# A change to a kernel

A Trainium2 kernel in raw Bass. Each change is traced through the code before it is run; then its result is given, and at the end why.

## The inputs

From the reference program:

~~~python
kernel_name = 'mk_adaln_d1_jaxref_r8_1b26e7'
~~~

The reference program's inputs, by name, type and shape:

~~~text
L0_attn_x: float32 [8, 1024, 128]
L0_attn_ln1_w: float32 [6, 128]
L0_attn_ln1_b: float32 [6, 128]
L0_attn_wq: float32 [6, 128, 128]
L0_attn_wk: float32 [6, 128, 128]
L0_attn_wv: float32 [6, 128, 128]
L0_attn_wo: float32 [6, 128, 128]
L0_attn_bo: float32 [6, 128]
L0_attn_ln2_w: float32 [6, 128]
L0_attn_ln2_b: float32 [6, 128]
L0_attn_w1: float32 [6, 128, 512]
L0_attn_w2: float32 [6, 512, 128]
L0_ffn_w_gate: float32 [352, 128]
L0_ffn_w_up: float32 [352, 128]
L0_ffn_w_down: float32 [128, 352]
L0_c: float32 [8, 128]
L0_wmod: float32 [128, 768]
~~~

## The kernel

This version passes the check below. Parts that the changes do not touch are left out, as marked.

~~~python
from contextlib import ExitStack
import numpy as np
import concourse.bass as bass
from concourse import mybir
F32 = mybir.dt.float32
F16 = mybir.dt.float16
I32 = mybir.dt.int32
ALU = mybir.AluOpType
ACT = mybir.ActivationFunctionType
AX = mybir.AxisListType
P = 128
LN_EPS = 1e-5
# ... lines 13 to 22 left out
def adaln_block(nc, x, ln1_w, ln1_b, wq, wk, wv, wo, bo, ln2_w, ln2_b, w1, w2,
                w_gate, w_up, w_down, cond, wmod, out):
    B, SEQ, D = x.shape
# ... lines 26 to 48 left out
    with ctx:
# ... lines 50 to 53 left out
        def after(eng, semaphore, value):
            if not (isinstance(value, int) and value <= 0):
                eng.wait_ge(semaphore, value)
# ... lines 57 to 140 left out
        front_hat_ready, front_scaled, front_ready = (sem(n) for n in ("front_hat_ready", "front_scaled", "front_ready"))
# ... lines 142 to 166 left out
        f_x_scales, f_h_scales = sem("f_x_scales"), sem("f_h_scales")
        f_x_n_ready, f_x_exponent, f_x_magic, f_x_lifted, f_x_round, f_x_q_ready, f_x_turned, f_x_q_t_ready = (
            sem(n) for n in ("f_x_n_ready", "f_x_exponent", "f_x_magic", "f_x_lifted", "f_x_round", "f_x_q_ready",
                             "f_x_turned", "f_x_q_t_ready"))
        f_gate_done, f_up_done, f_act_ready, f_up_ready = (
            sem(n) for n in ("f_gate_done", "f_up_done", "f_act_ready", "f_up_ready"))
        f_hid_ready, f_hid_n_ready, f_scale_kept, f_hid_exponent, f_hid_magic, f_hid_lifted, f_hid_round, f_hid_q_ready = (
            sem(n) for n in ("f_hid_ready", "f_hid_n_ready", "f_scale_kept", "f_hid_exponent", "f_hid_magic",
                             "f_hid_lifted", "f_hid_round", "f_hid_q_ready"))
        f_hid_turned, f_hid_q_t_ready = sem("f_hid_turned"), sem("f_hid_q_t_ready")
        f_down_done, f_scaled, f_out_ready, f_stored = (
            sem(n) for n in ("f_down_done", "f_scaled", "f_out_ready", "f_stored"))
        x_rows = x.rearrange("b (p t) d -> b p (t d)", t=T)
        out_rows = out.rearrange("b (p t) d -> b p (t d)", t=T)
        block = ctx.enter_context(nc.Block())
        @block.sync
        def _(sp):
            sp.dma_start(cond_s[:, 0:D], cond).then_inc(cond_loaded, 16)
            sp.dma_start(wmod_s, wmod).then_inc(wmod_loaded, 16)
            for n, rows in enumerate((ln1_w, ln1_b, ln2_w, ln2_b)):
                sp.dma_start(ln_rows[n * DEPTH:(n + 1) * DEPTH, :], rows).then_inc(ln_loaded, 16)
            for b in range(2):
                sp.dma_start(x_in[:, b * W:(b + 1) * W], x_rows[b]).then_inc(x_loaded[b], 16)
            sp.dma_start(stage[0].rearrange("p (l k) -> p l k", l=DEPTH), w1.rearrange("l f h -> f l h")).then_inc(stage_loaded, 16)
            for l in range(DEPTH):
                sp.dma_start(stage[1][:, l * HID:(l + 1) * HID].rearrange("p (c o) -> p c o", c=HC),
                             w2[l].rearrange("(c p) o -> p c o", p=P)).then_inc(stage_loaded, 16)
            bo_src = bo.rearrange("l o -> (l o)").rearrange("(a k) -> a k", a=1)
            sp.dma_start(bo_rows[:, :], bo_src.to_broadcast((P, DEPTH * D))).then_inc(bo_loaded, 16)
            def load_layer(l):
                after(sp, k_done, l * B)
                sp.dma_start(wk_s[:, :], wk[bass.ds(l, 1)].rearrange("l f o -> f (l o)")).then_inc(wk_ready, 16)
                after(sp, q_done, l * B)
                sp.dma_start(wq_s[:, :], wq[bass.ds(l, 1)].rearrange("l f o -> f (l o)")).then_inc(wq_ready, 16)
                after(sp, ctx_done, l * B)
                sp.dma_start(wv_s[:, :], wv[bass.ds(l, 1)].rearrange("l f o -> f (l o)")).then_inc(wv_ready, 16)
                after(sp, ctx_o_done, l * B)
                sp.dma_start(wo_s[:, :], wo[bass.ds(l, 1)].rearrange("l f o -> f (l o)")).then_inc(wo_ready, 16)
            def load_x(b):
                return sp.dma_start(x_in[:, bass.ds((b % 2) * W, W)], x_rows[bass.ds(b, 1)].rearrange("b p k -> p (b k)"))
            load_layer(0)
            sp.wait_ge(front_ready, 1)
            load_x(2).then_inc(x_rest_loaded, 16)
            for b in range(3, B):
                sp.wait_ge(x_rest_loaded, 16 * (b - 2))
                sp.wait_ge(front_ready, b - 1)
                load_x(b).then_inc(x_rest_loaded, 16)
            with sp.Fori(1, DEPTH) as l:
                load_layer(l)
            sp.wait_ge(front_ready, B)
            load_x(0).then_inc(x_back_loaded, 16)
            sp.wait_ge(x_back_loaded, 16)
            load_x(1).then_inc(x_back_loaded, 16)
            sp.wait_ge(attn_done, ITEMS)
            for n, wt in enumerate((w_gate, w_up)):
                c0 = n * IC * D
                sp.dma_start(f_w[:, c0:c0 + (IC - 1) * D].rearrange("p (c k) -> p c k", k=D),
                             wt[0:(IC - 1) * P, :].rearrange("(c p) k -> p c k", p=P)).then_inc(f_w_loaded, 16)
                sp.dma_start(f_w[0:REST, c0 + (IC - 1) * D:c0 + IC * D], wt[(IC - 1) * P:INNER, :]).then_inc(f_w_loaded, 16)
            sp.dma_start(f_w[:, 2 * IC * D:WCOLS], w_down).then_inc(f_w_loaded, 16)
            def store(b):
                sp.wait_ge(f_out_ready, 2 * b + 2)
                sp.dma_start(out_rows[bass.ds(b, 1)].rearrange("b p k -> p (b k)"),
                             x_all[:, bass.ds(b * W, W)]).then_inc(f_stored, 16)
            for b in range(2, B):
                sp.wait_ge(x_back_loaded, 16 * b)
                sp.wait_ge(f_x1_ready, 2 * (b - 1))
                load_x(b).then_inc(x_back_loaded, 16)
                if b >= 4:
                    store(b - 4)
            for b in range(B - 4, B):
                store(b)
            sp.wait_ge(f_stored, 16 * B)
        LAG = 5
        def phases(emit, engine):
            for v in range(B):
                emit(v, range(0, min(v, LAG) + 1))
            with engine.Fori(B, ITEMS) as v:
                emit(v, range(0, LAG + 1))
        def drain(emit, n):
            emit(ITEMS + n, range(n + 1, LAG + 1))
        def ffn_phases(emit, engine, first):
            for v in range(first, LAG + 1):
                emit(v, range(0, v + 1))
            with engine.Fori(LAG + 1, UNITS) as v:
                emit(v, range(0, LAG + 1))
            for v in range(UNITS, UNITS + LAG):
                emit(v, range(v - UNITS + 1, LAG + 1))
        @block.tensor
        def _(pe):
            pe.wait_ge(identity_ready, 1)
# ... lines 258 to 275 left out
            def prepare_bounds():
                pe.wait_ge(bounds_ready, 1)
                nc.tensor.transpose(mlp[0][0:KINDS, 0:P], bounds[:, :], identity[:, :]).then_inc(bounds_turned, 1)
            def prepare_downs():
                pe.wait_ge(downs_ready, 1)
                nc.tensor.matmul(mlp[1][:, 0:KINDS], down_rows[:, P:2 * P], identity[0:KINDS, 0:KINDS],
                                 start=True, stop=True).then_inc(downs_done, 1)
# ... lines 283 to 334 left out
            def turn_norm2(i):
                pe.wait_ge(norm2_ready, i + 1)
                if isinstance(i, int) and i == 0:
                    pe.wait_ge(mod_out_copied, B)
                else:
                    pe.wait_ge(hidden_copied, PIECES * i)
                for t in range(T):
                    last = nc.tensor.transpose(tile(ring_pair, t), tile(norm2, t), identity[:, :])
                last.then_inc(t2_done, 1)
            def first_mlp(i, n):
                h, c = n // HC, n % HC
                hi, lo = (w[:, bass.ds((i // B) * HID + c * P, P)] for w in (w1_hi, w1_lo))
                rows_hi, rows_lo = (a[:, h * HALF:(h + 1) * HALF] for a in (norm2_hi, norm2_lo))
                pe.wait_ge(weights_ready, DEPTH)
                if n == 0:
                    pe.wait_ge(norm2_t_ready, i + 1)
                after(pe, hidden_copied, PIECES * i + n - 1)
                nc.tensor.matmul(ring[n % 2], hi, rows_hi, start=True, stop=False)
                nc.tensor.matmul(ring[n % 2], lo, rows_hi, start=False, stop=False)
                pe.wait_ge(weights_ready, DEPTH)
                pe.wait_ge(norm2_lo_ready, i + 1)
                nc.tensor.matmul(ring[n % 2], hi, rows_lo, start=False, stop=True).then_inc(hidden_done, 1)
            def second_mlp(i, t):
                h = t // TH
                o = mlp[h][:, (t % TH) * D:(t % TH + 1) * D]
                if t % TH == 0:
                    pe.wait_ge(weights_ready, 2 * DEPTH)
                    pe.wait_ge(hidden_lo_ready, 2 * i + h + 1)
                    after(pe, x_ready, 2 * (i - 1) + h + 1)
                for c in range(HC):
                    hi, lo = (w[:, bass.ds((i // B) * HID + c * D, D)] for w in (w2_hi, w2_lo))
                    rows_hi, rows_lo = (a[:, c * W + t * D:c * W + (t + 1) * D] for a in (hidden_hi, hidden_lo))
                    nc.tensor.matmul(o, rows_hi, hi, start=(c == 0), stop=False)
                    nc.tensor.matmul(o, rows_hi, lo, start=False, stop=False)
                    last = nc.tensor.matmul(o, rows_lo, hi, start=False, stop=(c == HC - 1))
                if t % TH == TH - 1:
                    last.then_inc(mlp_done, 1)
            def emit(v, stages):
                ahead, attention, norm, first, second, late = (n in stages for n in range(LAG + 1))
                a, n, f, s = v - 1, v - 2, v - 3, v - 4
                if second: second_mlp(s, 0)
                if attention: product_q(a)
                if second: second_mlp(s, 1)
                if first: first_mlp(f, 0)
                if attention: turn_k(a)
# ... lines 380 to 391 stand in the diff
                if attention: context(a)
                if attention: turn_q(a)
                if first: first_mlp(f, 6)
                if attention: context_out(a)
                if first: first_mlp(f, 7)
                if attention: attend(a)
                if second: second_mlp(s, 5)
                if ahead: turn_norm1(v)
                if norm: turn_norm2(n)
# ... lines 401 to 408 stand in the diff
            pe.wait_ge(f_w_steps, W_STEPS)
            for n in range(2):
                for c in range(IC):
                    rows = P if c < IC - 1 else REST
                    last = nc.tensor.transpose(S0[:, n * HALF + c * P:n * HALF + c * P + rows],
                                               f_w_q[0:rows, (n * IC + c) * D:(n * IC + c + 1) * D], identity[0:rows, 0:rows])
                last.then_inc(f_w_turned, 1)
            for c in range(IC):
                rows = P if c < IC - 1 else REST
                last = nc.tensor.transpose(S1[0:rows, c * D:(c + 1) * D],
                                           f_w_q[:, 2 * IC * D + c * P:2 * IC * D + c * P + rows], identity[:, :])
            last.then_inc(f_w_turned, 1)
            drain(emit, 3)
            pe.wait_ge(x_ready, 2 * ITEMS)
            pe.wait_ge(f_w_ready, 4)
            fwt_gate, fwt_up, fwt_down = f_wt[:, 0:INNER], f_wt[:, INNER:2 * INNER], f_wt[:, 2 * INNER:]
            def products(u, t):
                rows_t = f_x_q_t[:, t * P:(t + 1) * P]
                after(pe, f_act_ready, TH * u + t - 1)
                nc.tensor.matmul(f_gate_bank[t % 2], rows_t, fwt_gate, start=True, stop=True).then_inc(f_gate_done, 1)
                after(pe, f_up_ready, TH * u + t - 1)
                nc.tensor.matmul(f_up_bank[t % 2], rows_t, fwt_up, start=True, stop=True).then_inc(f_up_done, 1)
            def emit_ffn(v, stages):
                if 2 in stages:
                    u = v - 2
                    pe.wait_ge(f_x_q_ready, u + 1)
                    after(pe, f_x_q_t_ready, u)
                    for t in range(TH):
                        last = nc.tensor.transpose(f_x_bank[:, t * P:(t + 1) * P], f_x_q[:, t * D:(t + 1) * D], identity[:, :])
                    last.then_inc(f_x_turned, 1)
                    pe.wait_ge(f_x_q_t_ready, u + 1)
                    products(u, 0)
                if 5 in stages:
                    u = v - 5
                    pe.wait_ge(f_hid_q_ready, u + 1)
                    for t in range(TH):
                        after(pe, f_hid_q_t_ready, TH * u + t - 1)
                        for c in range(IC):
                            rows = P if c < IC - 1 else REST
                            a = t * INNER + c * P
                            last = nc.tensor.transpose(f_turn_bank[t % 2][0:rows, c * P:(c + 1) * P],
                                                       f_hid_q[:, a:a + rows], identity[:, :])
# ... lines 451 to 468 left out
        def _(act):
# ... lines 470 to 510 left out
            def second_norm_t(i):
                act.wait_ge(t2_done, i + 1)
                if isinstance(i, int) and i == 0:
# ... lines 514 to 517 left out
                act.wait_ge(scales_ready, 1)
                after(act, norm2_lo_ready, i)
                act.activation(norm2_t, ring_pair[:, :], ACT.Identity, scale=layer_col(LN2W, i // B),
                               bias=layer_col(LN2B, i // B)).then_inc(norm2_t_ready, 1)
            def copy_hidden(i, n):
                h, c = n // HC, n % HC
                act.wait_ge(hidden_done, PIECES * i + n + 1)
                if c == 0:
                    after(act, hidden_lo_ready, 2 * (i - 1) + h + 1)
                act.activation(hidden_t[:, c * W + h * HALF:c * W + (h + 1) * HALF], ring[n % 2], ACT.Copy,
                               scale=HIDDEN_DOWN).then_inc(hidden_copied, 1)
            def hidden_high(i, h):
                act.wait_ge(leaky_done, 2 * i + h + 1)
                after(act, mlp_done, 2 * (i - 1) + h + 1)
                act.activation(half_rows(hidden_hi, h), half_rows(hidden_t, h), ACT.Copy).then_inc(hidden_hi_ready, 1)
            def front_hat(b):
                for t in range(T):
                    if t == 0:
                        act.wait_ge(ln_ready, 1)
                        act.wait_ge(rstd0_ready, b + 1)
                    last = act.activation(x_all[:, bass.ds(b * W + t * D, D)], x_in[:, bass.ds((b % 2) * W + t * D, D)], ACT.Identity,
                                          scale=rstd0[:, t:t + 1], bias=nmr0[:, t:t + 1])
                last.then_inc(front_hat_ready, 1)
            def prepare_weights(n):
                act.wait_ge(scales_ready, 1)
                for l in range(DEPTH):
                    c = (n + 1) * DEPTH + l
                    act.activation((w1_hi, w2_hi)[n][:, l * HID:(l + 1) * HID], stage[n][:, l * HID:(l + 1) * HID], ACT.Copy,
                                   scale=downs[:, c:c + 1]).then_inc(weights_hi_ready, 1)
            def emit(v, stages):
                ahead, attention, norm, first, second, late = (n in stages for n in range(LAG + 1))
                a, n, f = v - 1, v - 2, v - 3
                if first: copy_hidden(f, 0)
                if attention: copy_k(a)
                if attention: exp_q(a)
                if first: copy_hidden(f, 1)
                if norm: normalise2(n, 0)
                if first: copy_hidden(f, 2)
                if first: copy_hidden(f, 3)
                if norm: normalise2(n, 1)
                if first: copy_hidden(f, 4)
                if first: copy_hidden(f, 5)
                if attention: copy_q(a)
# ... lines 561 to 574 stand in the diff
            phases(emit, act)
            drain(emit, 0)
            drain(emit, 1)
            def gate_up(u, t):
                act.wait_ge(f_gate_done, TH * u + t + 1)
                if t == 0:
                    after(act, f_hid_ready, u)
                act.activation(f_act[:, t * INNER:(t + 1) * INNER], f_gate_bank[t % 2], ACT.Silu).then_inc(f_act_ready, 1)
                act.wait_ge(f_up_done, TH * u + t + 1)
                act.activation(f_up[:, t * INNER:(t + 1) * INNER], f_up_bank[t % 2], ACT.Copy).then_inc(f_up_ready, 1)
            def emit_ffn(v, stages):
                if 2 in stages:
                    u = v - 2
                    act.wait_ge(f_x_turned, u + 1)
                    after(act, f_up_done, TH * u)
                    act.activation(f_x_q_t, f_x_bank, ACT.Copy).then_inc(f_x_q_t_ready, 1)
                    gate_up(u, 0)
                if 5 in stages:
                    u = v - 5
                    for t in range(TH):
                        act.wait_ge(f_hid_turned, TH * u + t + 1)
                        if t == 0:
                            after(act, f_down_done, u)
                        to = f_hid_q_t.rearrange("p (c k) -> p c k", c=IC)[:, :, t * P:(t + 1) * P]
                        bank = f_turn_bank[t % 2].rearrange("p (c k) -> p c k", k=P)
                        act.activation(to[:, 0:IC - 1, :], bank[:, 0:IC - 1, :], ACT.Copy)
                        act.activation(to[0:REST, IC - 1, :], bank[0:REST, IC - 1, :], ACT.Copy).then_inc(f_hid_q_t_ready, 1)
                if 2 in stages:
                    gate_up(v - 2, 1)
                if 1 in stages:
                    act.wait_ge(f_x_exponent, v)
                    act.activation(f_x_m, f_x_m, ACT.Relu, scale=ROUND_MAGIC, bias=minus_magic[:, :]).then_inc(f_x_magic, 1)
                if 2 in stages:
                    for t in range(2, TH):
                        gate_up(v - 2, t)
                if 3 in stages:
                    act.wait_ge(f_hid_exponent, v - 2)
                    act.activation(f_hid_m, f_hid_m, ACT.Relu, scale=ROUND_MAGIC, bias=minus_magic[:, :]).then_inc(f_hid_magic, 1)
                if 0 in stages:
                    for t in range(TH):
                        if t == 0:
                            act.wait_ge(scales_ready, 1)
                            act.wait_ge(f_rstd_ready, v + 1)
# ... lines 618 to 633 left out
        def _(dve):
# ... lines 635 to 645 left out
            def held(value):
                return value if isinstance(value, int) else dve.snap(value)
# ... lines 648 to 668 left out
            def front_stats(b):
                dve.wait_ge(ln_ready, 1)
                if b < 2:
                    dve.wait_ge(x_loaded[b], 16)
                else:
                    dve.wait_ge(x_rest_loaded, 16 * (b - 1))
                after(dve, rstd0_ready, b)
                bn_rows(lambda t: x_in[:, bass.ds((b % 2) * W + t * D, D)], bn0, T, bn0_done)
                sums(bn0, T, bn0_done, mean0_steps, b)
                means(mean0, T, mean0_steps, b, sign=-1)
                variances(ve0, T, mean0_steps, ve0_ready, b)
            def front_apply(b):
                for t in range(T):
                    last = nc.vector.scalar_tensor_tensor(
                        out=x_all[:, bass.ds(b * W + t * D, D)], in0=x_in[:, bass.ds(b * W + t * D, D)],
                        scalar=mean0[:, t:t + 1], in1=mod_in[:, bass.ds(b * 2 * D + D, D)],
                        op0=ALU.add, op1=ALU.mult)
                last.then_inc(centred0, 1)
                dve.wait_ge(centred0, b + 1)
                dve.wait_ge(rstd0_ready, b + 1)
                for t in range(T):
                    last = nc.vector.scalar_tensor_tensor(
                        out=x_all[:, bass.ds(b * W + t * D, D)], in0=x_all[:, bass.ds(b * W + t * D, D)],
                        scalar=rstd0[:, t:t + 1], in1=mod_in[:, bass.ds(b * 2 * D, D)], op0=ALU.mult, op1=ALU.add)
                last.then_inc(front_ready, 1)
            def bn1_rows(i):
                dve.wait_ge(ln_ready, 1)
                if isinstance(i, int) and i < B:
                    dve.wait_ge(front_ready, i + 1)
# ... lines 698 to 783 left out
            def prepare_bounds():
                sizes = ups[:, 0:2 * DEPTH]
                norm = ln_cols[:, LN2W * DEPTH:(LN2B + 1) * DEPTH]
                nc.vector.tensor_scalar(sizes, norm, -1.0, None, ALU.mult).then_inc(bound_steps, 1)
                dve.wait_ge(stage_loaded, 16 * (DEPTH + 1))
                for n in range(2):
                    nc.vector.tensor_reduce(bounds[:, (n + 1) * DEPTH:(n + 2) * DEPTH], stage[n].rearrange("p (l k) -> p l k", l=DEPTH),
                                            AX.X, ALU.max, apply_absolute_value=True).then_inc(bound_steps, 1)
                dve.wait_ge(bound_steps, 1)
                nc.vector.tensor_tensor(sizes, sizes, norm, ALU.max).then_inc(bound_steps, 1)
                dve.wait_ge(bound_steps, 4)
                nc.vector.scalar_tensor_tensor(out=bounds[:, 0:DEPTH], in0=sizes[:, 0:DEPTH], scalar=1.01 * D ** 0.5,
                                               in1=sizes[:, DEPTH:2 * DEPTH], op0=ALU.mult, op1=ALU.add).then_inc(bounds_ready, 1)
            def power_of_two(ap):
                return nc.vector.tensor_scalar(ap.bitcast(I32), ap.bitcast(I32), EXPONENT_BITS, None, ALU.bitwise_and)
            def prepare_downs():
                dve.wait_ge(bounds_turned, 1)
                nc.vector.tensor_reduce(row_bounds[:, :], mlp[0][0:KINDS, 0:P], AX.X, ALU.max).then_inc(bound_steps, 1)
                dve.wait_ge(bound_steps, 5)
                nc.vector.tensor_scalar(row_bounds[:, :], row_bounds[:, :], BOUND_FLOOR, None, ALU.max).then_inc(bound_steps, 1)
                dve.wait_ge(bound_steps, 6)
                nc.vector.tensor_copy(down_rows[:, 0:P], row_bounds[:, :].to_broadcast((KINDS, P))).then_inc(bound_steps, 1)
                dve.wait_ge(bound_steps, 7)
                nc.vector.reciprocal(down_rows[:, P:2 * P], down_rows[:, 0:P]).then_inc(bound_steps, 1)
                dve.wait_ge(bound_steps, 8)
                power_of_two(down_rows[:, P:2 * P]).then_inc(downs_ready, 1)
            def prepare_scales():
                dve.wait_ge(downs_done, 1)
                nc.vector.tensor_copy(downs[:, :], mlp[1][:, 0:KINDS]).then_inc(bound_steps, 1)
                dve.wait_ge(bound_steps, 9)
                nc.vector.reciprocal(ups[:, :], downs[:, :]).then_inc(bound_steps, 1)
                dve.wait_ge(bound_steps, 10)
                nc.vector.tensor_scalar(ups[:, :], ups[:, :], 1.5, None, ALU.mult).then_inc(bound_steps, 1)
                dve.wait_ge(bound_steps, 11)
                power_of_two(ups[:, :]).then_inc(bound_steps, 1)
                for kind in (LN2W, LN2B):
                    col = ln_cols[:, kind * DEPTH:(kind + 1) * DEPTH]
                    nc.vector.scalar_tensor_tensor(out=col, in0=col, scalar=ROW_SIZE, in1=downs[:, 0:DEPTH],
                                                   op0=ALU.mult, op1=ALU.mult).then_inc(bound_steps, 1)
                nc.vector.tensor_scalar(downs[:, DEPTH:KINDS], downs[:, DEPTH:KINDS], WEIGHT_SIZE, None, ALU.mult).then_inc(bound_steps, 1)
                dve.wait_ge(bound_steps, 12)
                nc.vector.scalar_tensor_tensor(out=mlp_up[:, :], in0=ups[:, 0:DEPTH], scalar=1.0 / (ROW_SIZE * WEIGHT_SIZE * HIDDEN_DOWN),
                                               in1=ups[:, DEPTH:2 * DEPTH], op0=ALU.mult, op1=ALU.mult).then_inc(bound_steps, 1)
                dve.wait_ge(bound_steps, 16)
                nc.vector.scalar_tensor_tensor(out=mlp_up[:, :], in0=mlp_up[:, :], scalar=1.0 / WEIGHT_SIZE,
                                               in1=ups[:, 2 * DEPTH:KINDS], op0=ALU.mult, op1=ALU.mult).then_inc(scales_ready, 1)
            def prepare_weights(n):
                hi, lo = ((w1_hi, w1_lo), (w2_hi, w2_lo))[n]
                for l in range(DEPTH):
                    c = (n + 1) * DEPTH + l
                    dve.wait_ge(weights_hi_ready, n * DEPTH + l + 1)
                    nc.vector.scalar_tensor_tensor(out=lo[:, l * HID:(l + 1) * HID], in0=stage[n][:, l * HID:(l + 1) * HID],
                                                   scalar=downs[:, c:c + 1], in1=hi[:, l * HID:(l + 1) * HID],
                                                   op0=ALU.mult, op1=ALU.subtract).then_inc(weights_ready, 1)
            def emit(v, stages):
                ahead, attention, norm, first, second, late = (n in stages for n in range(LAG + 1))
                a, n, f, s = v - 1, v - 2, v - 3, v - 4
                if norm:
                    after(dve, rstd2_ready, n)
                    variances(ve2, T, mean2_steps, ve2_ready, n)
                if late: add_mlp(v - 5, 1)
                if isinstance(v, int) and 1 <= v < B - 2:
                    front_stats(v + 2)
                if attention: max_q(a)
                if attention: inverse_k(a)
                if attention: shift_q(a)
                if ahead: bn1_rows(v)
# ... lines 851 to 873 stand in the diff
                    sums(bn2, T, bn2_done, mean2_steps, a)
                if ahead: max_k(v)
                if attention:
# ... lines 877 to 887 stand in the diff
            front_stats(0)
            dve.wait_ge(mod_in_copied, 2)
            ca = mod_in[:, :].rearrange("p (b k) -> p b k", b=B)[:, :, D:2 * D]
            nc.vector.tensor_scalar(ca, ca, 1.0, None, ALU.add).then_inc(mod_in_ready, 1)
            dve.wait_ge(mod_in_ready, 1)
            front_apply(0)
            phases(emit, dve)
            drain(emit, 0)
            def blocks(ap):
                return ap.rearrange("p (g k) -> p g k", k=FP4_BLOCK)
            def spread(ap, n):
                return ap.unsqueeze(2).to_broadcast((P, n, FP4_BLOCK))
            def block_max(src, top):
                return nc.vector.tensor_reduce(top[:, :], blocks(src), AX.X, ALU.max, apply_absolute_value=True)
            def block_scale(top, scale):
                return nc.vector.tensor_scalar(scale[:, :], top[:, :], 1.0 / FP4_MAX, FP4_TINY, ALU.mult, ALU.max)
            def block_inverse(scale, inv):
                return nc.vector.reciprocal(inv[:, :], scale[:, :])
            def block_ties(inv):
                return nc.vector.tensor_scalar(inv[:, :], inv[:, :], -TIES_DOWN, None, ALU.mult)
            def exponent(magic, value):
                return nc.vector.tensor_scalar(magic.bitcast(I32), value.bitcast(I32), EXPONENT_BITS, None, ALU.bitwise_and)
            def lift(value, magic):
                return nc.vector.scalar_tensor_tensor(out=value, in0=magic, scalar=ROUND_MAGIC, in1=value, op0=ALU.add, op1=ALU.add)
            def lower(rounded, value, magic):
                return nc.vector.scalar_tensor_tensor(out=rounded, in0=magic, scalar=ROUND_MAGIC, in1=value, op0=ALU.add,
                                                      op1=ALU.subtract)
            n_w = WCOLS // FP4_BLOCK
            dve.wait_ge(f_w_loaded, 5 * 16)
            dve.wait_ge(f_w_padded, 2)
            block_max(f_w, f_w_max).then_inc(f_w_steps, 1)
            dve.wait_ge(f_w_steps, 1)
            block_scale(f_w_max, f_w_scale).then_inc(f_w_steps, 1)
            dve.wait_ge(f_w_steps, 2)
            block_inverse(f_w_scale, f_w_inv).then_inc(f_w_steps, 1)
            dve.wait_ge(f_w_steps, 3)
            block_ties(f_w_inv).then_inc(f_w_steps, 1)
            dve.wait_ge(f_w_steps, 4)
            nc.vector.tensor_tensor(blocks(f_w_n), blocks(f_w), spread(f_w_inv[:, :], n_w), ALU.mult).then_inc(f_w_steps, 1)
            dve.wait_ge(f_w_steps, 5)
            exponent(f_w_m, f_w_n).then_inc(f_w_steps, 1)
            dve.wait_ge(f_w_steps, 6)
            nc.vector.tensor_scalar(f_w_m, f_w_m, 1.0, ROUND_MAGIC, ALU.max, ALU.mult).then_inc(f_w_steps, 1)
# ... lines 931 to 1008 left out
                if 0 in stages:
                    dve.wait_ge(f_x_scales, 4 * v + 1)
                    after(dve, f_x_q_ready, v)
                    block_scale(f_x_max, f_x_scale).then_inc(f_x_scales, 1)
                if 2 in stages:
                    u = v - 2
                    dve.wait_ge(f_h_scales, 4 * u + 2)
                    after(dve, f_hid_n_ready, u)
                    block_inverse(f_h_scale_next, f_h_inv).then_inc(f_h_scales, 1)
                if 0 in stages:
                    dve.wait_ge(f_x_scales, 4 * v + 2)
                    after(dve, f_x_n_ready, v)
                    block_inverse(f_x_scale, f_x_inv).then_inc(f_x_scales, 1)
                if 2 in stages:
                    u = v - 2
                    dve.wait_ge(f_h_scales, 4 * u + 3)
                    block_ties(f_h_inv).then_inc(f_h_scales, 1)
                if 0 in stages:
                    dve.wait_ge(f_x_scales, 4 * v + 3)
                    block_ties(f_x_inv).then_inc(f_x_scales, 1)
            drain(emit, 1)
            emit_ffn(0, range(0, 1))
            drain(emit, 2)
            emit_ffn(1, range(0, 2))
            drain(emit, 3)
            drain(emit, 4)
            ffn_phases(emit_ffn, dve, 2)
        @block.gpsimd
        def _(pool):
            pool.memset(identity[:, :], 0.0).then_inc(const_steps, 1)
            pool.memset(head_mask[:, :], 1.0).then_inc(const_steps, 1)
            pool.memset(minus_half[:, :], -0.5).then_inc(const_steps, 1)
            pool.memset(minus_magic[:, :], -ROUND_MAGIC).then_inc(const_steps, 1)
            pool.wait_ge(const_steps, 4)
            pool.affine_select(out=identity[:, :], in_=identity[:, :], compare_op=ALU.not_equal, fill=1.0, base=0,
                               pattern=[[-1, P]], channel_multiplier=1).then_inc(identity_ready, 1)
            m = head_mask[:, :].rearrange("p (h d) -> p h d", d=DH)
            pool.affine_select(out=m, in_=m, compare_op=ALU.is_ge, fill=0.0, base=0,
                               pattern=[[-DH, HEADS], [0, DH]], channel_multiplier=1).then_inc(const_steps, 1)
            pool.wait_ge(const_steps, 5)
            pool.affine_select(out=m, in_=m, compare_op=ALU.is_ge, fill=0.0, base=DH - 1,
                               pattern=[[DH, HEADS], [0, DH]], channel_multiplier=-1).then_inc(mask_ready, 1)
            def root(rstd, ve, tiles, ve_count, rstd_ready):
                return pool.tensor_tensor(rstd[:, 0:tiles], ve[:, 0:tiles], minus_half[:, 0:tiles], ALU.pow).then_inc(rstd_ready, 1)
            def front_root(b):
                pool.wait_ge(ve0_ready, b + 1)
                after(pool, front_ready, b)
                root(rstd0, ve0, T, b + 1, pow0_done)
                pool.wait_ge(pow0_done, b + 1)
                pool.tensor_tensor(nmr0[:, :], mean0[:, :], rstd0[:, :], ALU.mult).then_inc(rstd0_ready, 1)
            def front_rows(b):
                xb = x_all[:, bass.ds(b * W, W)].rearrange("p (t d) -> p t d", d=D)
                sa, ca = (mod_in[:, bass.ds(b * 2 * D + n * D, D)].unsqueeze(1).to_broadcast((P, T, D)) for n in range(2))
                pool.wait_ge(mod_in_ready, 1)
                pool.wait_ge(front_hat_ready, b - 1)
                pool.tensor_tensor(xb, xb, ca, ALU.mult).then_inc(front_scaled, 1)
                pool.wait_ge(mod_in_ready, 1)
                pool.wait_ge(front_scaled, b - 1)
                pool.tensor_tensor(xb, xb, sa, ALU.add).then_inc(front_ready, 1)
            def root1(j):
                pool.wait_ge(ve1_ready, j + 1)
                after(pool, norm1_ready, j)
                root(rstd1, ve1, T, j + 1, rstd1_ready)
            def root2(i):
                pool.wait_ge(ve2_ready, i + 1)
                after(pool, norm2_ready, i)
                root(rstd2, ve2, T, i + 1, pow2_done)
                pool.wait_ge(pow2_done, i + 1)
                pool.tensor_tensor(nmr2[:, :], mean2[:, :], rstd2[:, :], ALU.mult).then_inc(rstd2_ready, 1)
            def norm2_low(i):
                pool.wait_ge(norm2_t_ready, i + 1)
                after(pool, hidden_done, PIECES * i)
                pool.tensor_tensor(norm2_lo, norm2_t, norm2_hi, ALU.subtract).then_inc(norm2_lo_ready, 1)
            def hidden_low(i, h):
                pool.wait_ge(hidden_hi_ready, 2 * i + h + 1)
                after(pool, mlp_done, 2 * (i - 1) + h + 1)
                pool.tensor_tensor(half_rows(hidden_lo, h), half_rows(hidden_t, h), half_rows(hidden_hi, h),
                                   ALU.subtract).then_inc(hidden_lo_ready, 1)
            def normalise_q(i):
                pool.wait_ge(q_rec_ready, i + 1)
                after(pool, q_turned, i)
                pool.tensor_tensor(q_prob.rearrange("p (g d) -> p g d", d=DH), q_exp.rearrange("p (g d) -> p g d", d=DH),
                                   q_rec[:, :].unsqueeze(2).to_broadcast((P, GROUPS, DH)), ALU.mult).then_inc(q_prob_ready, 1)
            def emit(v, stages):
                ahead, attention, norm, first, second, late = (n in stages for n in range(LAG + 1))
# ... lines 1094 to 1107 stand in the diff
            pool.wait_ge(hidden_lo_ready, 2 * (ITEMS - 3) + 1)
            pool.wait_ge(attn_done, ITEMS)
            for n in range(2):
                c = (n * IC + IC - 1) * D
                pool.memset(f_w[REST:P, c:c + D], 0.0).then_inc(f_w_padded, 1)
            def blocks(ap):
                return ap.rearrange("p (g k) -> p g k", k=FP4_BLOCK)
            def spread(ap, n):
                return ap.unsqueeze(2).to_broadcast((P, n, FP4_BLOCK))
            def tiles(ap):
                return ap.rearrange("p (t d) -> p t d", d=D)
            def rows(u, n):
                return mod_out[:, bass.ds((u // 2) * 4 * D + n * D, D)].unsqueeze(1).to_broadcast((P, TH, D))
            def gate(u):
                pool.wait_ge(x_ready, 2 * (ITEMS - B) + u + 1)
                xu = x_all[:, bass.ds(u * HALF, HALF)]
                pool.tensor_tensor(tiles(f_g), tiles(xu), rows(u, 0), ALU.mult).then_inc(f_gated, 1)
                pool.wait_ge(x_back_loaded, 16 * (u // 2 + 1))
                pool.wait_ge(f_gated, u + 1)
                pool.tensor_tensor(xu, f_g, x_in[:, bass.ds((u % 4) * HALF, HALF)], ALU.add).then_inc(f_x1_ready, 1)
            def emit_ffn(v, stages):
                if 0 in stages:
                    gate(v)
                if 1 in stages:
                    u = v - 1
                    pool.wait_ge(f_x_scales, 4 * u + 4)
                    pool.tensor_tensor(blocks(f_x_n), blocks(f_h), spread(f_x_inv[:, :], TH * XB), ALU.mult).then_inc(f_x_n_ready, 1)
                if 3 in stages:
                    u = v - 3
                    pool.wait_ge(f_h_scales, 4 * u + 4)
                    after(pool, f_hid_round, u)
                    pool.tensor_tensor(blocks(f_hid_n), blocks(f_hid), spread(f_h_inv[:, :], TH * IB), ALU.mult).then_inc(f_hid_n_ready, 1)
                if 0 in stages:
                    pool.wait_ge(f_ve_ready, v + 1)
                    after(pool, f_x_hat_ready, v)
                    root(rstd0, ve0, TH, v + 1, f_pow_done)
                    pool.wait_ge(f_pow_done, v + 1)
                    pool.tensor_tensor(nmr0[:, 0:TH], mean0[:, 0:TH], rstd0[:, 0:TH], ALU.mult).then_inc(f_rstd_ready, 1)
                if 1 in stages:
                    u = v - 1
                    pool.wait_ge(f_x_round, u + 1)
                    pool.tensor_tensor(blocks(f_x_q), blocks(f_x_q), spread(f_x_scale[:, :], TH * XB), ALU.mult).then_inc(f_x_q_ready, 1)
# ... lines 1150 to 1185 left out
~~~

## The check

Each version is built for the chip and then run in the instruction-level simulator with its race detector on. The run must end, and the outputs must be finite and agree with the reference within bounds. A version can fail by a data race, a semaphore race, a deadlock, NaN or inf, wrong values, a read of memory that it has not written, or a refusal by the build. The simulator fills memory that was never written with NaN and refuses most reads of bytes that still belong to an earlier tile. The race detector takes semaphore waits and drains, with what follows from them, as order. Queue order serves between TensorE's matmuls and transposes, except in the row-tile case below; on another engine it does not order a compute instruction's write after an earlier compute instruction's read, whatever the distance. It also counts as data races, when nothing orders them, two engines on one PSUM bank and 32-partition quadrant, reads included; two matmuls from different row tiles of one tiling mode into one bank and quadrant; and two Pool instructions in which different Q7 cores both read or both write the same 16 partitions, the cores being counted from each operand's start partition. A wait on an engine's compute instruction covers its earlier compute instructions. Most reads of SBUF or PSUM bytes last written under another tensor's name are refused, padding included.

## Change 1, to the kernel above

~~~diff
--- before.py
+++ after.py
@@ -380,12 +380,14 @@
                 if first: first_mlp(f, 1)
                 if second: second_mlp(s, 2)
                 if first: first_mlp(f, 2)
+                if isinstance(v, int) and v == 2:
+                    prepare_bounds()
                 if attention: product_z(a)
-                if isinstance(v, int) and v == 1:
-                    prepare_bounds()
                 if first: first_mlp(f, 3)
                 if second: second_mlp(s, 3)
                 if attention: turn_z(a)
+                if isinstance(v, int) and v == 2:
+                    prepare_downs()
                 if first: first_mlp(f, 4)
                 if second: second_mlp(s, 4)
                 if first: first_mlp(f, 5)
@@ -401,8 +403,6 @@
                 if second: second_mlp(s, 6)
                 if ahead: product_k(v)
                 if second: second_mlp(s, 7)
-                if isinstance(v, int) and v == 1:
-                    prepare_downs()
             phases(emit, pe)
             for n in range(3):
                 drain(emit, n)
@@ -561,14 +561,12 @@
                 if first: hidden_high(f, 0)
                 if first: copy_hidden(f, 6)
                 if first: copy_hidden(f, 7)
-                if isinstance(v, int) and 1 <= v < B - 2:
-                    front_hat(v + 2)
                 if ahead: first_norm_t(v)
                 if norm: second_norm_t(n)
                 if first: hidden_high(f, 1)
                 if ahead: exp_k(v)
-                if isinstance(v, int) and v == 0:
-                    front_hat(2)
+                if isinstance(v, int) and v + 2 < B:
+                    front_hat(v + 2)
                 if isinstance(v, int) and v == 2:
                     prepare_weights(0)
                     prepare_weights(1)
@@ -851,23 +849,22 @@
                 if attention: sum_q(a)
                 if ahead: sums(bn1, T, bn1_done, mean1_steps, v)
                 if attention: inverse_q(a)
+                if isinstance(v, int) and v == 2:
+                    prepare_downs()
                 if attention: scale_z(a)
                 if ahead: means(mean1, T, mean1_steps, v)
                 if attention: affine_z(a)
                 if ahead:
                     after(dve, rstd1_ready, v)
                     variances(ve1, T, mean1_steps, ve1_ready, v)
+                if isinstance(v, int) and v == 2:
+                    prepare_scales()
                 if first: leaky(f, 0)
                 if attention: mask_context(a)
                 if second: add_mlp(s, 0)
                 if attention: bias_context(a)
                 if ahead: normalise1(v)
-                if isinstance(v, int) and v == 0:
-                    front_stats(1)
-                    front_apply(1)
                 if attention: add_attention(a)
-                if isinstance(v, int) and v == 1:
-                    prepare_downs()
                 if first: leaky(f, 1)
                 if attention:
                     bn2_rows(a)
@@ -877,11 +874,12 @@
                     after(dve, rstd2_ready, a)
                     means(mean2, T, mean2_steps, a, sign=-1)
                 if isinstance(v, int) and v == 0:
+                    front_stats(1)
+                    front_apply(1)
                     front_stats(2)
+                if isinstance(v, int) and v == 1:
                     prepare_bounds()
-                if isinstance(v, int) and v == 1:
                     prepare_gates()
-                    prepare_scales()
                 if isinstance(v, int) and v == 2:
                     prepare_weights(0)
                     prepare_weights(1)
@@ -1094,14 +1092,16 @@
                 if first: norm2_low(v - 3)
                 if norm: root2(v - 2)
                 if second: hidden_low(v - 4, 1)
+                if isinstance(v, int) and 1 <= v < B - 2:
+                    front_root(v + 2)
                 if attention: normalise_q(v - 1)
                 if ahead: root1(v)
+                if isinstance(v, int) and 2 <= v + 1 < B:
+                    front_rows(v + 1)
                 if first: hidden_low(v - 3, 0)
                 if isinstance(v, int) and v == 0:
                     front_root(1)
-                if isinstance(v, int) and v + 2 < B:
-                    front_root(v + 2)
-                    front_rows(v + 2)
+                    front_root(2)
             front_root(0)
             phases(emit, pool)
             drain(emit, 0)
~~~

### Trace

Step 1. The diff, hunk by hunk.
- PE, first hunk: `prepare_bounds()` moves from v=1 after `product_z` to v=2 before it; `prepare_downs()` goes to v=2 after `turn_z`. Touches mlp[0], mlp[1], bounds_ready, bounds_turned, downs_ready, downs_done.
- PE, second hunk: the old v=1 `prepare_downs()` is removed.
- ACT: `front_hat(v + 2)` for v≥1 moves to after `exp_k(v)` and joins the v=0 case. Touches x_all, x_in, rstd0, nmr0, front_hat_ready.
- DVE, first hunk: `prepare_downs()` goes to v=2 after `inverse_q`, `prepare_scales()` to v=2 after `variances(ve1…)`; `front_stats(1)` and `front_apply(1)` leave the middle of v=0. Touches bound_steps, scales_ready, ups, downs, ln_cols.
- DVE, second hunk: `front_stats(1)`, `front_apply(1)` stand at the end of v=0 before `front_stats(2)`; `prepare_bounds()` moves to the end of v=1.
- Pool: `front_root(v + 2)` for 1 ≤ v < B-2 stands before `normalise_q`; `front_rows(v + 1)` stands after `root1(v)`; v=0 ends with `front_root(1)`, `front_root(2)`. Touches rstd0, nmr0, ve0_ready, front_ready, pow0_done, rstd0_ready, front_scaled, x_all.

Step 2. Is the bounds chain still acyclic? DVE raises bounds_ready at the end of v=1. PE turns the bounds at v=2 before `product_z(1)`. DVE `prepare_downs` waits `bounds_turned, 1` at v=2 after `inverse_q(1)`, before `scale_z(1)`, and raises downs_ready. PE `prepare_downs` follows `turn_z(1)`. DVE `prepare_scales` waits `downs_done, 1` after `affine_z(1)`. If `turn_z` waits for `affine_z`, that instruction is ahead of `prepare_scales` in the DVE queue, so no cycle closes there. The bodies of `product_z` and `turn_z` are left out, so this holds only as far as the printed order shows.

Step 3. Do the bound_steps constants still agree? The order is bounds, downs, scales as before. `prepare_bounds` gives 1 to 4; `prepare_downs` gives 5 to 8. In `prepare_scales` the copy is 9, the reciprocal 10, the multiply 11, the power of two 12, the two ln columns 13 and 14, the downs scaling 15 and the first mlp_up 16. `dve.wait_ge(bound_steps, 16)` matches.

Step 4. Do the users of scales_ready come late enough? ACT `second_norm_t(0)` runs at v=2 and waits `scales_ready, 1`. ACT's earlier v=2 work is printed in part: `normalise2(0, …)`, `copy_q(1)`, `first_norm_t(2)`. DVE reaches `prepare_scales` before `normalise1(2)`, and nothing printed there needs `second_norm_t(0)`. `prepare_weights` stays at the end of v=2 on both engines. mlp[0] and mlp[1] are next used by `second_mlp` at v=4, behind weights_ready, which follows scales_ready. No conflict shows in the banks; `prepare_gates` is left out.

Step 5. Front chain at v=0. DVE gives item 0: `front_stats(0)` makes ve0_ready 1, Pool's `front_root(0)` makes rstd0_ready 1, and `front_apply(0)` makes front_ready 1. Pool's emit(0) then has `root1(0)`, satisfied by DVE's `variances(ve1…)`. `front_rows(v + 1)` asks `2 <= v + 1`, which is false at v=0. Then `front_root(1)` waits ve0_ready 2 and front_ready 1. DVE `front_stats(1)` at the end of v=0 waits rstd0_ready 1 and gives ve0_ready 2. rstd0_ready becomes 2, and `front_apply(1)` gives front_ready 2.

Step 6. Item 2 in the same trip. SP loads x(2) after front_ready 1 into half 0 of x_in, whose reader `front_apply(0)` is finished. DVE `front_stats(2)` waits x_rest_loaded 16 and rstd0_ready 2, giving ve0_ready 3. Pool `front_root(2)` waits ve0_ready 3 and front_ready 2, both reached, giving rstd0_ready 3. ACT `front_hat(2)` at the end of its v=0 waits rstd0_ready 3 and gives front_hat_ready 1. It increments front_hat_ready only, not front_ready. Trip 0 finishes.

Step 7. Who raises front_ready from 2 to 3? The printed increments are `front_apply` (`last.then_inc(front_ready, 1)`, called for b=0 and b=1) and Pool's `front_rows` (`ALU.add).then_inc(front_ready, 1)`, for b from 2 to B-1). That is B increments in all, which agrees with `sp.wait_ge(front_ready, B)`. The third one is therefore the last instruction of `front_rows(2)`, which the new code calls at v=1.

Step 8. Pool trip v=1. `first`, `norm` and `second` are false, so the first added line runs: B exceeds 3, since SP stores `range(B - 4, B)` and DVE takes front items past 2, so `1 <= v < B - 2` is true and `front_root(3)` is issued. Its waits are `pool.wait_ge(ve0_ready, b + 1)`, that is 4, and `after(pool, front_ready, b)`, that is front_ready ≥ 3. `after` skips only values ≤ 0, so the wait is real.
Does ve0_ready 4 arrive? SP's x(3) needs front_ready 2 and x_rest_loaded 16, both present. DVE `front_stats(3)` at v=1 needs x_rest_loaded 32 and rstd0_ready 3, both reached. So the first wait is satisfied.
Does front_ready 3 arrive? `front_rows(2)` stands behind it in the same Pool queue, after `normalise_q(0)` and `root1(1)`. A queue takes its instructions in order, and a wait at its head holds what follows. The Pool waits for its own later instruction.

Step 9. Was this wait met before? Formerly emit(0) ended with `front_root(2)`, `front_rows(2)`, so front_ready could be 3 before `front_root(3)` in emit(1). The new placement puts root 3 ahead of rows 2 while the guard stays at b. The guard's purpose is rstd0 and nmr0, still read by ACT's `front_hat(2)`; front_hat_ready 1 would suffice for that reader, but the code waits for the later stage.

Step 10. Can another engine free it? DVE at v=1 goes on to attention work for item 0 and then stands behind `normalise_q(0)`'s consumers. ACT reaches at most `front_hat(3)`, which waits rstd0_ready 4, given only by the stuck `front_root(3)`. SP's x(4) waits front_ready 3. None of them increments front_ready.

Step 11. Remaining placement: DVE's mean0. `front_stats(2)` rewrites mean0 after `front_apply(1)` waited for centred0 2 and rstd0_ready 2, so its readers on DVE and Pool are complete. No race is met before the stop.

Step 12. Weighing. The bounds, downs and scales move is consistent in its counts, and trip 0 of the front chain completes. The self-wait of Pool at v=1 on front_ready 3 holds on every schedule and needs no unseen line. The forecast is that the run stops with Pool at `front_root(3)` and the other engines waiting behind it.

Verdict before the run: it deadlocks (chance of passing: 2 in 100).

### Result

The version deadlocked.

~~~text
DeadlockException: Deadlock detected!
simulate(): machine quiescent with 26 timeline(s) still parked — deadlock:
  core 0 I-234: parked on SemWait { wait: SyncWait { sync_type: semaphore, id: 166, ant_name: Some("q_prob_ready"), wait_mode: sem_ge_imm, wait_value: Some(1), wait_reg: None }, receive_overhead_ns: 29 }
  core 0 I-2958: parked on SemWait { wait: SyncWait { sync_type: semaphore, id: 167, ant_name: Some("q_turned"), wait_mode: sem_ge_imm, wait_value: Some(1), wait_reg: None }, receive_overhead_ns: 8 }
  core 0 I-4207: parked on SemWait { wait: SyncWait { sync_type: semaphore, id: 175, ant_name: Some("ctx_o_done"), wait_mode: sem_ge_imm, wait_value: Some(1), wait_reg: None }, receive_overhead_ns: 7 }
[cut]
~~~

## Trying a fix

Steps 8 to 10 found this fault. In the cut message, `q_prob_ready` 1 is raised by `normalise_q(0)`, queued behind the stuck `front_root(3)`. The waits on `q_turned` 1 and `ctx_o_done` 1 are likely downstream. The guard must count the scalars' readers, ACT's `front_hat`, instead of `front_rows`.

~~~diff
--- before.py
+++ after.py
@@ -1051,5 +1051,8 @@
             def front_root(b):
                 pool.wait_ge(ve0_ready, b + 1)
-                after(pool, front_ready, b)
+                if b <= 2:
+                    after(pool, front_ready, b)
+                else:
+                    pool.wait_ge(front_hat_ready, b - 2)
                 root(rstd0, ve0, T, b + 1, pow0_done)
                 pool.wait_ge(pow0_done, b + 1)
~~~

`front_root(3)` then needs `front_hat_ready` 1, given by ACT at the end of v=0, so Pool reaches `front_rows(2)`. In general `front_hat(b - 1)` is increment b - 2 and the last reader of `rstd0` and `nmr0`; its own wait on `rstd0_ready` also covers Pool's earlier read of `rstd0`. Items 1 and 2 keep the guard for `front_apply`. The remaining risk is the moved bounds chain at v=2, which the stop hid and whose neighbours are partly left out. Chance of passing: 87 in 100.

The patched version passed the check.

The run confirms in the simulator that the stop is gone and that the bounds chain moved to v=2 passes too; the patched version was not run on a chip. The patch cures the fault and gives up no part of the change. "The guard must count the scalars' readers" is too strong: placing `front_rows(v + 1)` ahead of `front_root(v + 2)` would also break the cycle, but would give up the early root. That order was not run.

## Why change 1 failed

A wait that only a later instruction of its own queue can satisfy never ends. The rule comes from the code's order together with the Trainium skill's page on PSUM (PSUM — Partial Sum Buffer), which calls the GpSimdE queue strict FIFO. Before the change emit(0) ran `front_root(2)` and `front_rows(2)` before emit(1) reached `front_root(3)`, so the same `after` line was safe. A chip would hang as well (not run).

The trace in hindsight. The forecast was right, and by the real cause. Steps 7 and 8 decided it, and both hold. Step 9 correctly saw that the ACT reader's own count is enough for item 3; the patched version waits for it. Step 2 rested on the left-out bodies of `product_z` and `turn_z`, and step 4 on the left-out `prepare_gates`. The patched version leaves the moved bounds, downs and scales blocks alone and passes, so those doubts close for the simulator.

To carry over. When a step is split so that its next item's first half is issued ahead of the current item's second half on one queue, recount every reuse wait in the first half: one that asks for the count which the current item's second half raises waits for an instruction behind it, while one that asks for a count already reached by earlier items is safe from this deadlock. Let the wait count the real readers of the reused buffer, if none of them stands behind it, or keep the second half ahead of it.
